# An extra 2-byte transposing load on the sync queue, with its own small SBUF tile and semaphore

A Trainium2 kernel in raw Bass, reviewed for correctness before it was run.

## The reference

~~~python
import numpy as np
import jax
import jax.numpy as jnp
def _softmax(x, axis=-1):
    return jax.nn.softmax(x, axis=axis)
def _gelu(x):
    return jax.nn.gelu(x, approximate=True)
def _silu(x):
    return jax.nn.silu(x)
def _sigmoid(x):
    return jax.nn.sigmoid(x)
def _layernorm(x, axis=-1, eps=1e-05):
    m = jnp.mean(x, axis=axis, keepdims=True)
    v = jnp.var(x, axis=axis, keepdims=True)
    return (x - m) / jnp.sqrt(v + eps)
def _scatter_add(tgt, idx, src, axis=0):
    return tgt.at[idx].add(src)
def _segment_sum(src, seg, n):
    return jax.ops.segment_sum(src, seg, n)
kernel_name = 'mk_adaln_attn_ffn_d1_seqx_r8_38d985'
def setup_inputs(seed: int=0):
    np.random.seed(seed)
    _w = jnp.asarray
    def _rec_inputs():
        import jax
        import jax.numpy as jnp
        _rk = jax.random.key(seed)
        x = -7.109e-05 + 0.9999 * jax.random.normal(jax.random.fold_in(_rk, 1), (128, 32, 512), jnp.float32)
        _lenS = 32 - jax.random.randint(jax.random.fold_in(_rk, 7), (128,), 0, max(1, 32 // 4) + 1, jnp.int32)
        _lenS2 = 32 - jax.random.randint(jax.random.fold_in(_rk, 8), (128,), 0, max(1, 32 // 4) + 1, jnp.int32)
        itok_B_0_15 = jax.random.randint(jax.random.fold_in(_rk, 11), (128,), 0, 16, jnp.int32)
        itok_B_3_7 = jax.random.randint(jax.random.fold_in(_rk, 12), (128,), 3, 8, jnp.int32)
        return (x, itok_B_0_15, itok_B_3_7)
    x, itok_B_0_15, itok_B_3_7 = _rec_inputs()
    def _L0_cond_setup():
        import jax, jax.numpy as jnp
        import numpy as np
        B, C, T = (64, 32, 512)
        S, D = (16, 32)
        key = jax.random.key(seed)
        k1, k2, k3 = jax.random.split(key, 3)
        x = jax.random.normal(k1, (B, C, T), dtype=jnp.float32)
        condition = jax.random.randint(k2, (B,), 0, S, dtype=jnp.int64)
        bound = float(np.sqrt(6.0 / C))
        weights = jax.random.uniform(k3, (S, C, D), dtype=jnp.float32, minval=-bound, maxval=bound)
        return {'x': x, 'condition': condition, 'weights': weights}
    _L0_cond_all = _L0_cond_setup()
    _L0_cond_in = {k: v for k, v in _L0_cond_all.items() if k in ('weights',)}
    del _L0_cond_all
    def _L0_attn_setup():
        import jax, jax.numpy as jnp
        import numpy as np
        import math
        D_MODEL = 512
        N_HEADS = 32
        HEAD_DIM = D_MODEL // N_HEADS
        CLIP_QKV = 8.0
        ALIBI_BIAS_MAX = 8
        LN_EPS = 1e-05
        def _alibi_slopes(total_num_heads: int, alibi_bias_max: int) -> jnp.ndarray:
            next_p2 = 2 ** math.ceil(math.log2(total_num_heads))
            m = jnp.arange(1, next_p2 + 1, dtype=jnp.float32) * (alibi_bias_max / next_p2)
            slopes = 1.0 / jnp.power(2.0, m)
            if next_p2 != total_num_heads:
                slopes = jnp.concatenate([slopes[1::2], slopes[::2]])[:total_num_heads]
            return slopes
        def _layer_norm(x, w, b):
            mu = jnp.mean(x, axis=-1, keepdims=True)
            var = jnp.var(x, axis=-1, keepdims=True)
            return (x - mu) * jax.lax.rsqrt(var + LN_EPS) * w + b
        key = jax.random.key(seed)
        k0, k1, k2 = jax.random.split(key, 3)
        B, S = (2, 256)
        return {'hidden_states': jax.random.normal(k0, (B, S, D_MODEL), dtype=jnp.float32), 'w_qkv': jax.random.normal(k1, (3 * D_MODEL, D_MODEL), dtype=jnp.float32) * 0.02, 'q_ln_w': jnp.ones((D_MODEL,), jnp.float32), 'q_ln_b': jnp.zeros((D_MODEL,), jnp.float32), 'k_ln_w': jnp.ones((D_MODEL,), jnp.float32), 'k_ln_b': jnp.zeros((D_MODEL,), jnp.float32), 'w_out': jax.random.normal(k2, (D_MODEL, D_MODEL), dtype=jnp.float32) * 0.02}
    _L0_attn_all = _L0_attn_setup()
    _L0_attn_in = {k: v for k, v in _L0_attn_all.items() if k in ('w_qkv', 'q_ln_w', 'q_ln_b', 'k_ln_w', 'k_ln_b', 'w_out')}
    del _L0_attn_all
    def _L0_cond2_setup():
        import jax, jax.numpy as jnp
        import numpy as np
        MAX_LORAS, OUT, IN = (8, 512, 512)
        B, S = (4, 256)
        key = jax.random.key(seed)
        k1, k2, k3 = jax.random.split(key, 3)
        x = jax.random.normal(k1, (B, S, IN), dtype=jnp.float32)
        weight = jax.random.normal(k2, (MAX_LORAS, OUT, IN), dtype=jnp.float32) * 0.02
        adapter_ids = jax.random.randint(k3, (B,), 0, MAX_LORAS, dtype=jnp.int32)
        return {'x': x, 'weight': weight, 'adapter_ids': adapter_ids}
    _L0_cond2_all = _L0_cond2_setup()
    _L0_cond2_in = {k: v for k, v in _L0_cond2_all.items() if k in ('weight',)}
    del _L0_cond2_all
    def _L0_ffn_setup():
        import jax, jax.numpy as jnp
        import numpy as np
        HID, INT, LAT, NE, K = (512, 1024, 256, 8, 2)
        LN_EPS = 1e-05
        def _layernorm(x, gamma, beta):
            mu = jnp.mean(x, axis=-1, keepdims=True)
            var = jnp.var(x, axis=-1, keepdims=True)
            return (x - mu) * jax.lax.rsqrt(var + LN_EPS) * gamma + beta
        key = jax.random.key(seed)
        ks = jax.random.split(key, 8)
        s = lambda d: 1.0 / np.sqrt(d)
        return {'hidden_states': jax.random.normal(ks[0], (4, 256, HID), jnp.float32), 'gate_w': jax.random.normal(ks[1], (HID, NE), jnp.float32) * s(HID), 'up_w': jax.random.normal(ks[2], (HID, INT), jnp.float32) * s(HID), 'down_w': jax.random.normal(ks[3], (INT, HID), jnp.float32) * s(INT), 'fc1_w': jax.random.normal(ks[4], (HID, LAT), jnp.float32) * s(HID), 'fc2_w': jax.random.normal(ks[5], (LAT, HID), jnp.float32) * s(LAT), 'expert_w': jax.random.normal(ks[6], (LAT, LAT), jnp.float32), 'ln_gamma': jnp.ones((HID,), jnp.float32), 'ln_beta': jnp.zeros((HID,), jnp.float32)}
    _L0_ffn_all = _L0_ffn_setup()
    _L0_ffn_in = {k: v for k, v in _L0_ffn_all.items() if k in ('gate_w', 'up_w', 'down_w', 'fc1_w', 'fc2_w', 'expert_w', 'ln_gamma', 'ln_beta')}
    del _L0_ffn_all
    return {'x': x, 'itok_B_0_15': itok_B_0_15, 'itok_B_3_7': itok_B_3_7, 'L0_cond_weights': _L0_cond_in['weights'], 'L0_attn_w_qkv': _L0_attn_in['w_qkv'], 'L0_attn_q_ln_w': _L0_attn_in['q_ln_w'], 'L0_attn_q_ln_b': _L0_attn_in['q_ln_b'], 'L0_attn_k_ln_w': _L0_attn_in['k_ln_w'], 'L0_attn_k_ln_b': _L0_attn_in['k_ln_b'], 'L0_attn_w_out': _L0_attn_in['w_out'], 'L0_cond2_weight': _L0_cond2_in['weight'], 'L0_ffn_gate_w': _L0_ffn_in['gate_w'], 'L0_ffn_up_w': _L0_ffn_in['up_w'], 'L0_ffn_down_w': _L0_ffn_in['down_w'], 'L0_ffn_fc1_w': _L0_ffn_in['fc1_w'], 'L0_ffn_fc2_w': _L0_ffn_in['fc2_w'], 'L0_ffn_expert_w': _L0_ffn_in['expert_w'], 'L0_ffn_ln_gamma': _L0_ffn_in['ln_gamma'], 'L0_ffn_ln_beta': _L0_ffn_in['ln_beta']}
def reference(x, itok_B_0_15, itok_B_3_7, L0_cond_weights, L0_attn_w_qkv, L0_attn_q_ln_w, L0_attn_q_ln_b, L0_attn_k_ln_w, L0_attn_k_ln_b, L0_attn_w_out, L0_cond2_weight, L0_ffn_gate_w, L0_ffn_up_w, L0_ffn_down_w, L0_ffn_fc1_w, L0_ffn_fc2_w, L0_ffn_expert_w, L0_ffn_ln_gamma, L0_ffn_ln_beta):
    import jax
    import jax.numpy as jnp
    def _L0_cond_ref(x, condition, weights):
        import jax, jax.numpy as jnp
        import numpy as np
        B, C, T = (64, 32, 512)
        S, D = (16, 32)
        W = weights[condition]
        return jnp.einsum('bct,bcd->bdt', x, W)
    def _L0_attn_ref(hidden_states, w_qkv, q_ln_w, q_ln_b, k_ln_w, k_ln_b, w_out):
        import jax, jax.numpy as jnp
        import numpy as np
        import math
        D_MODEL = 512
        N_HEADS = 32
        HEAD_DIM = D_MODEL // N_HEADS
        CLIP_QKV = 8.0
        ALIBI_BIAS_MAX = 8
        LN_EPS = 1e-05
        def _alibi_slopes(total_num_heads: int, alibi_bias_max: int) -> jnp.ndarray:
            next_p2 = 2 ** math.ceil(math.log2(total_num_heads))
            m = jnp.arange(1, next_p2 + 1, dtype=jnp.float32) * (alibi_bias_max / next_p2)
            slopes = 1.0 / jnp.power(2.0, m)
            if next_p2 != total_num_heads:
                slopes = jnp.concatenate([slopes[1::2], slopes[::2]])[:total_num_heads]
            return slopes
        def _layer_norm(x, w, b):
            mu = jnp.mean(x, axis=-1, keepdims=True)
            var = jnp.var(x, axis=-1, keepdims=True)
            return (x - mu) * jax.lax.rsqrt(var + LN_EPS) * w + b
        B, S, D = hidden_states.shape
        qkv = jnp.einsum('bsd,ed->bse', hidden_states, w_qkv)
        qkv = jnp.clip(qkv, -CLIP_QKV, CLIP_QKV)
        q, k, v = jnp.split(qkv, 3, axis=-1)
        q = _layer_norm(q, q_ln_w, q_ln_b)
        k = _layer_norm(k, k_ln_w, k_ln_b)
        q = q.reshape(B, S, N_HEADS, HEAD_DIM)
        k = k.reshape(B, S, N_HEADS, HEAD_DIM)
        v = v.reshape(B, S, N_HEADS, HEAD_DIM)
        scale = HEAD_DIM ** (-0.5)
        scores = jnp.einsum('bqhd,bkhd->bhqk', q, k) * scale
        pos = jnp.arange(S)
        rel = pos[None, :] - pos[:, None]
        slopes = _alibi_slopes(N_HEADS, ALIBI_BIAS_MAX)
        bias = slopes[:, None, None] * rel.astype(jnp.float32)
        causal = rel <= 0
        scores = jnp.where(causal[None, None], scores + bias[None], -jnp.inf)
        probs = jax.nn.softmax(scores, axis=-1)
        attn = jnp.einsum('bhqk,bkhd->bqhd', probs, v).reshape(B, S, D)
        return jnp.einsum('bsd,ed->bse', attn, w_out)
    def _L0_cond2_ref(x, weight, adapter_ids):
        import jax, jax.numpy as jnp
        import numpy as np
        MAX_LORAS, OUT, IN = (8, 512, 512)
        B, S = (4, 256)
        w = weight[adapter_ids]
        return jnp.einsum('bsi,boi->bso', x, w)
    def _L0_ffn_ref(hidden_states, gate_w, up_w, down_w, fc1_w, fc2_w, expert_w, ln_gamma, ln_beta):
        import jax, jax.numpy as jnp
        import numpy as np
        HID, INT, LAT, NE, K = (512, 1024, 256, 8, 2)
        LN_EPS = 1e-05
        def _layernorm(x, gamma, beta):
            mu = jnp.mean(x, axis=-1, keepdims=True)
            var = jnp.var(x, axis=-1, keepdims=True)
            return (x - mu) * jax.lax.rsqrt(var + LN_EPS) * gamma + beta
        logits = jnp.einsum('bsh,he->bse', hidden_states, gate_w)
        routing_weights, selected_experts = jax.lax.top_k(logits, K)
        h = jax.nn.relu(jnp.einsum('bsh,hi->bsi', hidden_states, up_w)) ** 2
        shared_out = jnp.einsum('bsi,ih->bsh', h, down_w)
        x_latent = jnp.einsum('bsh,hl->bsl', hidden_states, fc1_w)
        expert_out = jnp.einsum('bsl,lm->bsm', x_latent, expert_w)
        moe_out = expert_out * jnp.sum(routing_weights, axis=-1, keepdims=True)
        routed_out = jnp.einsum('bsl,lh->bsh', moe_out, fc2_w)
        return _layernorm(shared_out + routed_out, ln_gamma, ln_beta)
    x = x + _L0_attn_ref(_L0_cond_ref(x, itok_B_0_15, L0_cond_weights), L0_attn_w_qkv, L0_attn_q_ln_w, L0_attn_q_ln_b, L0_attn_k_ln_w, L0_attn_k_ln_b, L0_attn_w_out)
    x = x + _L0_ffn_ref(_L0_cond2_ref(x, L0_cond2_weight, itok_B_3_7), L0_ffn_gate_w, L0_ffn_up_w, L0_ffn_down_w, L0_ffn_fc1_w, L0_ffn_fc2_w, L0_ffn_expert_w, L0_ffn_ln_gamma, L0_ffn_ln_beta)
    return x
_drawn_inputs = setup_inputs
def setup_inputs(seed=0):
    import zlib
    import numpy as np
    out = dict(_drawn_inputs(seed))
    spreads = {'L0_attn_q_ln_w': (1.0, 0.6),
     'L0_attn_q_ln_b': (0.0, 0.548),
     'L0_attn_k_ln_w': (1.0, 0.574),
     'L0_attn_k_ln_b': (0.0, 0.8),
     'L0_ffn_ln_gamma': (1.0, 0.2),
     'L0_ffn_ln_beta': (0.0, 0.1)}
    factors = {}
    for name, (base, spread) in spreads.items():
        noise = np.random.default_rng([zlib.crc32(name.encode()), seed]).standard_normal(out[name].shape)
        drawn = base * np.exp(spread * noise) if base else spread * noise
        out[name] = jnp.asarray(drawn.astype(out[name].dtype))
    for name, factor in factors.items():
        out[name] = (out[name] * factor).astype(out[name].dtype)
    return out
~~~

## The kernel before

This version passed the check below.

Parts that the change does not touch are left out, as marked.

~~~python
from contextlib import ExitStack
import numpy as np
import concourse.bass as bass
from concourse import mybir
F32 = mybir.dt.float32
F32R = mybir.dt.float32r
BF16 = mybir.dt.bfloat16
I32 = mybir.dt.int32
ALU = mybir.AluOpType
ACT = mybir.ActivationFunctionType
AX = mybir.AxisListType
P = 128
BATCHES, SEQ, DM = 128, 32, 512
TOKENS = BATCHES * SEQ
BPT = P // SEQ
TILES = TOKENS // P
KC = DM // P
HEADS, HD = 32, 16
HPC = P // HD
HG = HEADS // BPT
ROWS = 2
HPR = HPC // ROWS
RP = P // ROWS
VD = HD + 1
VW = BPT * VD
STYLES = 16
ADAPTERS = 8
SLOTS = (BATCHES + ADAPTERS * (BPT - 1)) // BPT
INNER = 1024
FC = INNER // P
LAT = 256
LC = LAT // P
EXPERTS = 8
GROUP = 4
GROUPS = TILES // GROUP
UP_CHUNKS = KC * INNER // DM
ROUTE_CHUNKS = KC
CHUNKS = UP_CHUNKS + ROUTE_CHUNKS + FC
CLIP = 8.0
SCALE = HD ** -0.5
EPS = 1e-5
MASKED = -1e30
ABSENT = 2.0 ** 17
C_BIAS = 0
C_IDENT = C_BIAS + HEADS * SEQ
C_WMASK = C_IDENT + P
C_ROW = C_WMASK + P
C_SLOT = C_ROW + P
C_VAL = C_SLOT + SLOTS * BPT
C_COL = C_VAL + SEQ
C_PMOD = C_COL + 1
C_POW = C_PMOD + 1
C_SIZE = C_POW + 2
def head_order():
    n = np.arange(HEADS).reshape(KC, ROWS, HPR)
    return n.transpose(1, 0, 2).reshape(-1)
def feature_order():
    c, r, d, h = np.meshgrid(np.arange(KC), np.arange(ROWS), np.arange(HD), np.arange(HPR), indexing="ij")
    return ((c * HPC + r * HPR + h) * HD + d).reshape(-1)
def constants():
    p = np.arange(P)
    q = p % SEQ
    c = np.zeros((P, C_SIZE), np.float32)
    m = np.arange(1, HEADS + 1, dtype=np.float32) * np.float32(8 / HEADS)
    slopes = (np.float32(1.0) / np.power(np.float32(2.0), m)).astype(np.float32)
    rel = (np.arange(SEQ)[None, :] - q[:, None]).astype(np.float32)
    bias = slopes[head_order()][None, :, None] * rel[:, None, :]
    c[:, C_BIAS:C_IDENT] = np.where(rel[:, None, :] <= 0, bias, np.float32(MASKED)).reshape(P, -1)
    c[:, C_IDENT:C_WMASK] = np.eye(P)
    own = p[:, None] // SEQ == np.arange(BPT)[None, :]
    c[:, C_WMASK:C_ROW] = np.repeat(own, SEQ, axis=1)
    c[:, C_ROW:C_SLOT] = p[None, :]
    c[:, C_SLOT:C_VAL] = np.arange(SLOTS * BPT)[None, :]
    c[:, C_VAL:C_COL] = (SEQ * p - ABSENT)[:, None]
    c[:, C_COL] = p
    c[:, C_PMOD] = q
    c[:, C_POW:C_POW + 2] = -0.5
    return c
def program(nc, x, style_ids, adapter_ids, style_w, wqkv, wo, qk_ln, w2, w_up, w_down, fc1t, expert,
            fc2, gate, ffn_ln, consts, out):
    x1_rows = nc.dram_tensor("x1_rows", [TOKENS, DM], F32, kind="Internal").ap()
    y_rows = nc.dram_tensor("y_rows", [TOKENS, DM], F32, kind="Internal").ap()
    route_rows = nc.dram_tensor("route_rows", [P, KC, DM], F32, kind="Internal").ap()
    ffn_parts = [nc.dram_tensor(f"ffn_{n}", [CHUNKS, P, DM], F32, kind="Internal").ap() for n in ("high", "low")]
    top = ExitStack()
    def tiles_in(stack):
        def sb(name, shape, dt=F32):
            return stack.enter_context(nc.sbuf_tensor(name, shape, dt))
        return sb
    sb = tiles_in(top)
    def psum(name, shape, dt=F32):
        return top.enter_context(nc.psum_tensor(name, shape, dt))
    def sem(name):
        return top.enter_context(nc.semaphore(name))
    cst = sb("cst", [P, C_SIZE])
    ident = cst[:, C_IDENT:C_WMASK]
    bias = cst[:, C_BIAS:C_IDENT].rearrange("p (h k) -> p h k", h=HEADS)
    qkln = sb("qkln", [P, 4 * KC])
    slot_rows = sb("slot_rows", [P, SLOTS], I32)
    slot_adapter = sb("slot_adapter", [1, SLOTS], I32)
    bank = [psum(f"bank{i}", [P, DM]) for i in range(2, 8)]
    pair = psum("pair", [P, 2, DM])
    B2, B3, B4, B5, B6, B7 = (b[:, :] for b in bank)
    tile_rows = sb("tile_rows", [P, TILES], I32)
    style_idx = sb("style_idx", [P, TILES], I32)
    gate_raw = sb("gate_raw", [P, KC, EXPERTS])
    gate_hl = sb("gate_hl", [P, KC, 2, EXPERTS], F32R)
    early = ExitStack()
    esb = tiles_in(early)
    fc1_sb = esb("fc1_sb", [P, LC, DM])
    fc2_sb = esb("fc2_sb", [P, LC, DM])
    latT = esb("latT", [P, LC, DM])
    ex_sb = esb("ex_sb", [P, LC, LAT])
    early.close()
    loaded = ExitStack()
    w2t = tiles_in(loaded)("w2t", [P, KC, DM])
    loaded.close()
    w2_lo = sb("w2_lo", [P, KC, DM], F32R)
    w2_hi = sb("w2_hi", [P, KC, DM], F32R)
    xgT_hi = sb("xgT_hi", [P, DM], F32R)
    xgT_lo = sb("xgT_lo", [P, DM], F32R)
    xg = [sb(f"xg{i}", [P, DM]) for i in range(2)]
    ys = [sb(f"ys{i}", [P, DM]) for i in range(2)]
    XR, VR = 8, 5
    att = ExitStack()
    asb = tiles_in(att)
    wqkv_hi = asb("wqkv_hi", [P, 3, KC, DM], F32R)
    wqkv_lo = asb("wqkv_lo", [P, 3, KC, DM], F32R)
    h_hi = [asb(f"h_hi{i}", [P, KC, P], F32R) for i in range(2)]
    h_lo = [asb(f"h_lo{i}", [P, KC, P], F32R) for i in range(2)]
    xt = [asb(f"xt{i}", [P, DM]) for i in range(4)]
    qn = [asb(f"qn{i}", [P, DM]) for i in range(2)]
    kn = [asb(f"kn{i}", [P, DM]) for i in range(2)]
    style_rows = [asb(f"style_rows{i}", [P, SEQ]) for i in range(XR)]
    style_bd = [asb(f"style_bd{i}", [P, BPT, SEQ]) for i in range(2)]
    vf = [asb(f"vf{i}", [P, DM]) for i in range(2)]
    q_hi = asb("q_hi", [P, KC, P], BF16)
    q_lo = asb("q_lo", [P, KC, P], BF16)
    wo_hi = asb("wo_hi", [P, BPT, DM], F32R)
    wo_lo = asb("wo_lo", [P, BPT, DM], F32R)
    v_hl = [asb(f"v_hl{i}", [P, 2, HEADS, VD], BF16) for i in range(VR)]
    prep = ExitStack()
    psb = tiles_in(prep)
    stage = [psb(f"stage{i}", [P, KC, DM]) for i in range(4)]
    ids_row = psb("ids_row", [P, BATCHES], I32)
    ids_col = psb("ids_col", [P, 1], I32)
    style_col = psb("style_col", [P, 1], I32)
    idr = psb("idr", [P, BATCHES])
    idc = psb("idc", [P, 1])
    stylec = psb("stylec", [P, 1])
    keyr = psb("keyr", [P, BATCHES])
    keyc = psb("keyc", [P, 1])
    before = psb("before", [P, BATCHES])
    after = psb("after", [P, BATCHES])
    same = psb("same", [P, BATCHES])
    rank = psb("rank", [P, 1])
    sorted_row = psb("sorted_row", [P, 1])
    at_rank = psb("at_rank", [P, BATCHES])
    style_of = psb("style_of", [P, SEQ])
    row_of = psb("row_of", [P, SEQ])
    within = psb("within", [P, 1])
    within_i = psb("within_i", [P, 1], I32)
    place_i = psb("place_i", [P, 1], I32)
    place = psb("place", [P, 1])
    first = psb("first", [P, 1])
    earlier = psb("earlier", [P, 1])
    slot_no = psb("slot_no", [P, 1])
    column = psb("column", [P, 1])
    onehot = psb("onehot", [P, SLOTS * BPT])
    scaled = psb("scaled", [P, TILES])
    table_f = [psb(f"table_f{i}", [P, SLOTS]) for i in range(4)]
    prep.close()
    k_hl = asb("k_hl", [P, 2, KC * P], BF16)
    probsT = asb("probsT", [P, HEADS * SEQ])
    kx = asb("kx", [P, HPR, 2, KC * P], BF16)
    probs = asb("probs", [P, HEADS, SEQ])
    xt += [asb(f"xt{i}", [P, DM]) for i in (4, 5)]
    vx = asb("vx", [P, BPT, 2, HEADS, VD], BF16)
    p_hi = asb("p_hi", [P, HEADS * SEQ], BF16)
    p_lo = asb("p_lo", [P, HEADS * SEQ], BF16)
    xt.append(asb("xt6", [P, DM]))
    stats = [asb(f"stats{i}", [P, 2, 6]) for i in range(2)]
    mean_var = [asb(f"mean_var{i}", [P, 2, 2]) for i in range(2)]
    var_eps = [asb(f"var_eps{i}", [P, 2]) for i in range(2)]
    neg_mean = [asb(f"neg_mean{i}", [P, 2]) for i in range(2)]
    rstd = [asb(f"rstd{i}", [P, 2]) for i in range(2)]
    shift = [asb(f"shift{i}", [P, 2]) for i in range(2)]
    row_max = asb("row_max", [P, HEADS])
    recip = asb("recip", [P, 2, 4, BPT])
    on = asb("on", [P, BPT, HG, HD])
    o_hi = asb("o_hi", [P, BPT, P], F32R)
    o_lo = asb("o_lo", [P, BPT, P], F32R)
    xt.append(asb("xt7", [P, DM]))
    x1t = [asb(f"x1t{i}", [P, DM]) for i in range(2)]
    att.close()
    TOK = GROUP * P
    u_hi, u_lo = [None] * FC, [None] * FC
    def u_tiles(chunks, parts=("u_hi", "u_lo")):
        for f in chunks:
            for n in parts:
                {"u_hi": u_hi, "u_lo": u_lo}[n][f] = sb(f"{n}{f}", [P, TOK], F32R)
    up_hi = sb("up_hi", [P, UP_CHUNKS, DM], F32R)
    u_tiles(range(4), ("u_hi",))
    up_lo = sb("up_lo", [P, UP_CHUNKS, DM], F32R)
    u_tiles(range(4), ("u_lo",))
    yt = sb("yt", [P, GROUP, DM])
    yT_hi, yT_lo = [sb("yT_hi0", [P, KC, TOK], F32R)], [sb("yT_lo0", [P, KC, TOK], F32R)]
    act = [sb(f"act{i}", [P, TOK]) for i in range(2)]
    u_tiles([4])
    yT_hi.append(sb("yT_hi1", [P, KC, TOK], F32R))
    yT_lo.append(sb("yT_lo1", [P, KC, TOK], F32R))
    route_hi = sb("route_hi", [P, ROUTE_CHUNKS, DM], F32R)
    route_lo = sb("route_lo", [P, ROUTE_CHUNKS, DM], F32R)
    sb("pad", [P, 160])
    down_hi = sb("down_hi", [P, FC, DM], F32R)
    down_lo = sb("down_lo", [P, FC, DM], F32R)
    u_tiles(range(5, FC))
    gates = sb("gates", [2 * EXPERTS, TOK])
    gates_t = sb("gates_t", [P, GROUP, 2 * EXPERTS])
    logits = sb("logits", [P, GROUP, EXPERTS])
    best = sb("best", [P, GROUP, 8])
    weight = [sb(f"weight{i}", [P, GROUP]) for i in range(2)]
    fstats = sb("fstats", [P, 6])
    fmv = [sb(f"fmv{i}", [P, 2]) for i in range(2)]
    fve = [sb(f"fve{i}", [P, 1]) for i in range(2)]
    frstd = [sb(f"frstd{i}", [P, 1]) for i in range(2)]
    first_y = ExitStack()
    yt_first = tiles_in(first_y)("yt_first", [P, GROUP, DM])
    first_y.close()
    total = [sb(f"total{i}", [P, DM]) for i in range(2)]
    ot = [sb(f"ot{i}", [P, DM]) for i in range(2)]
    rounding = ExitStack()
    rsb = tiles_in(rounding)
    w_low = rsb("w_low", [P, DM], F32R)
    w_high = rsb("w_high", [P, DM], F32R)
    rounding.close()
    last_k = ExitStack()
    k_last = tiles_in(last_k)("k_last", [P, 2, KC * P], BF16)
    last_k.close()
    x1g = [sb(f"x1g{i}", [P, DM]) for i in range(2)]
    w_raw = x1g[0]
    lnw = cst[:, C_BIAS:C_IDENT].rearrange("p (a n) -> p a n", a=2)
    route_f = [ys[0], ys[1], total[0], total[1]]
    s_cst, s_ids, s_masks, s_qkln = sem("s_cst"), sem("s_ids"), sem("s_masks"), sem("s_qkln")
    s_fc1, s_fc2, s_lat, s_latc = sem("s_fc1"), sem("s_fc2"), sem("s_lat"), sem("s_latc")
    s_route, s_routec, s_kept = sem("s_route"), sem("s_routec"), sem("s_kept")
    s_stage = [sem(f"s_stage{i}") for i in range(4)]
    s_whi, s_wlo = sem("s_whi"), sem("s_wlo")
    s_t = sem("s_t")
    s_tp = sem("s_tp")
    s_tables = sem("s_tables")
    STEP_AT_RANK, STEP_FIRST, STEP_ONEHOT = 9, 21, 24
    a_x = [sem(f"a_load{i}") for i in range(XR)]
    a_store = [sem(f"a_store{i}") for i in range(2)]
    names = ("style", "h", "hhi", "hlo", "pq", "pk", "pv", "cq", "ck", "bn", "aggr", "eps", "neg", "rstd", "shift",
             "qn", "kn", "tq", "tk", "qT", "kT", "qhi", "qlo", "khi", "klo", "kx", "cv", "vhi",
             "vlo", "vx", "s", "sb", "max", "sub", "exp", "pT", "phi", "plo", "o", "rec",
             "on", "ot", "ohi", "olo", "r", "x1", "ones", "zero")
    A = {n: sem(f"a_{n}") for n in names}
    PER = {"bn": 2, "sb": 2, "on": 2, "kx": 16 * HPR, "vx": 16 * BPT}
    T = TILES
    LAG = 6
    LAST = T - LAG - 1
    EARLY = 5
    def slot_up(m):
        return LAST + 1 + 2 * m
    def slot_down(m):
        return LAST + 2 + 2 * m
    def upto(e, name, i):
        if i >= 0:
            e.wait_ge(A[name], PER.get(name, 1) * (i + 1))
    r_raw, r_high, r_bank, r_low, r_kept = (sem(f"r_{n}") for n in ("raw", "high", "bank", "low", "kept"))
    m_gate, m_ghi, m_glo = sem("m_gate"), sem("m_ghi"), sem("m_glo")
    m_up, m_route, m_down = sem("m_up"), sem("m_route"), sem("m_down")
    d_zero, d_w2, d_x = sem("d_zero"), sem("d_w2"), [sem("d_x0"), sem("d_x1")]
    d_y = [sem("d_y0"), sem("d_y1")]
    d_t, d_tc, d_tl, d_m, d_mc = sem("d_t"), sem("d_tc"), sem("d_tl"), sem("d_m"), sem("d_mc")
    d_whi, d_wlo = sem("d_whi"), sem("d_wlo")
    f_ln, f_y = sem("f_ln"), sem("f_y")
    f_x1 = [sem(f"f_res{i}") for i in range(2)]
    f_out = [sem(f"f_out{i}") for i in range(2)]
    fn = ("t", "hi", "lo", "g", "gc", "gt", "gtc", "log", "best", "w", "u", "relu", "act", "uhi", "ulo", "rp", "dr", "route",
          "tot", "bn", "aggr", "eps", "rstd", "gam", "bet", "res")
    S = {n: sem(f"f_{n}_") for n in fn}
    def turned(m, c):
        return (B4, B5)[c % 2] if m else (B4, B6, B5, B3)[c]
    def rows_of(m):
        return yt if m else yt_first
    def first_up(m):
        return 0 if m else EARLY
    def turns(m, f):
        if m:
            return (f - 2,) if 0 <= f - 2 < KC else ()
        return {5: (0,), 6: (1,), 7: (2, 3)}[f]
    def slot_at(m):
        return (1, 3) if m else (5, 6)
    def last_slot(m):
        return min((BPT * GROUP * (m + 1) - 1 + (ADAPTERS - 1) * (BPT - 1)) // BPT, SLOTS - 1)
    with nc.Block() as block:
        @block.sync
        def _(e):
            e.dma_start(cst[:, C_WMASK:C_SIZE], consts[:, C_WMASK:C_SIZE]).then_inc(s_cst, 16)
            for dst, src in ((ids_row[:, :], adapter_ids.broadcast_to([P, BATCHES])),
                             (ids_col[:, :], adapter_ids.rearrange("o b -> b o")),
                             (style_col[:, :], style_ids.rearrange("o b -> b o"))):
                e.dma_start(dst, src).then_inc(s_ids, 16)
            for dst, src in ((ex_sb, expert), (fc1_sb, fc1t)):
                e.dma_start(dst[:, :, :], src).then_inc(s_fc1, 16)
            def load_stage(n):
                e.dma_start(stage[n][:, :, :], wqkv[:, n] if n < 3 else wo).then_inc(s_stage[n], 16)
            load_stage(0)
            e.dma_start(fc2_sb[:, :, :], fc2).then_inc(s_fc2, 16)
            load_stage(1)
            e.wait_ge(a_x[0], 32)
            load_stage(2)
            e.dma_start(qkln[:, :], qk_ln).then_inc(s_qkln, 16)
            e.dma_start(cst[:, 0:C_WMASK], consts[:, 0:C_WMASK]).then_inc(s_masks, 16)
            load_stage(3)
            for c in range(KC):
                e.wait_ge(s_routec, c + 1)
                e.dma_start(route_rows[:, c, :], route_f[c][:, :]).then_inc(s_kept, 16)
            e.dma_start(gate_raw[:, :, :], gate).then_inc(m_gate, 16)
            e.wait_ge(s_tables, 2)
            e.wait_ge(s_route, KC)
            def load_w2(s):
                if s:
                    e.wait_ge(d_m, s)
                adapter = e.value_load(slot_adapter[0:1, s:s + 1], min_val=0, max_val=ADAPTERS - 1)
                e.dma_start(w2t[:, :, :].rearrange("p (o c) n -> p o (c n)", o=1),
                            w2[:, bass.ds(adapter, 1), :]).then_inc(d_w2, 16)
            def load_chunk(n):
                if n:
                    e.wait_ge(r_kept, 32 * n)
                if n < UP_CHUNKS:
                    half = DM * (n % 2)
                    src = w_up[:, n // 2, half:half + DM]
                elif n < UP_CHUNKS + ROUTE_CHUNKS:
                    e.wait_ge(s_kept, 16 * KC)
                    src = route_rows[:, n - UP_CHUNKS, :]
                else:
                    src = w_down[:, n - UP_CHUNKS - ROUTE_CHUNKS, :]
                e.dma_start(w_raw[:, :], src).then_inc(r_raw, 16)
            def keep_chunk(n):
                e.wait_ge(r_high, n + 1)
                e.dma_start(ffn_parts[0][n], w_high[:, :].bitcast(F32)).then_inc(r_kept, 16)
                e.wait_ge(r_low, n + 1)
                e.dma_start(ffn_parts[1][n], w_low[:, :].bitcast(F32)).then_inc(r_kept, 16)
            def load_y(m):
                rows = slice(TOK * m, TOK * m + TOK)
                if m == 0:
                    e.wait_ge(s_kept, 16 * KC)
                elif m == 1:
                    upto(e, "pv", T - 1)
                else:
                    e.wait_ge(S["t"], KC * m)
                for s in (last_slot(m) - 1, last_slot(m)):
                    e.wait_ge(d_y[s % 2], 16 * (s // 2 + 1))
                e.dma_start(rows_of(m)[:, :, :], y_rows[rows, :].rearrange("(t p) n -> p t n", p=P)).then_inc(f_y, 16)
            def load_x1(n):
                if n >= 2:
                    e.wait_ge(S["res"], n - 1)
                e.dma_start(x1g[n % 2][:, :], x1_rows[P * n:P * n + P, :]).then_inc(f_x1[n % 2], 16)
            def spread_k(t):
                upto(e, "khi", t)
                upto(e, "klo", t)
                upto(e, "s", t - 1)
                src = k_hl if t < T - 1 else k_last
                for h in range(HPR):
                    e.dma_start(kx[h::HPR, h, :, :], src[h::HPR, :, :]).then_inc(A["kx"], 16)
            def spread_v(t):
                upto(e, "vhi", t)
                upto(e, "vlo", t)
                upto(e, "o", t - 1)
                for b in range(BPT):
                    rows = slice(SEQ * b, SEQ * b + SEQ)
                    e.dma_start(vx[rows, b, :, :, :], v_hl[t % VR][rows, :, :, :]).then_inc(A["vx"], 16)
            def store_x1(t):
                upto(e, "x1", t)
                e.dma_start(x1_rows[P * t:P * t + P, :], x1t[t % 2][:, :]).then_inc(a_store[t % 2], 16)
            for i in range(T):
                if i >= LAG - 1:
                    store_x1(i - 5)
                if i == 2:
                    e.wait_ge(A["ones"], 2 * VR)
                    e.wait_ge(A["zero"], 2)
                if i >= 2:
                    spread_k(i - 2)
                if 0 <= i - 4 < CHUNKS:
                    load_chunk(i - 4)
                if i >= 3:
                    spread_v(i - 3)
                if i == T - 4:
                    load_y(0)
                if i == T - 1:
                    load_y(1)
                if i >= LAG - 1:
                    load_w2(i - LAG + 1)
                if 0 <= i - 4 < CHUNKS:
                    keep_chunk(i - 4)
            spread_k(T - 2)
            store_x1(T - 5)
            spread_v(T - 3)
            spread_k(T - 1)
            spread_v(T - 2)
            store_x1(T - 4)
            store_x1(T - 3)
            spread_v(T - 1)
            upto(e, "sb", T - 1)
            e.dma_start(cst[:, C_BIAS:C_IDENT], ffn_ln.broadcast_to([P, 2 * DM])).then_inc(f_ln, 16)
            store_x1(T - 2)
            store_x1(T - 1)
            for m in range(GROUPS):
                if m == 0:
                    for n in range(2):
                        e.wait_ge(a_store[n], 16 * (T // 2))
                    e.wait_ge(r_kept, 32 * CHUNKS)
                    upto(e, "kx", T - 1)
                for n in range(GROUP * m, GROUP * m + 2):
                    load_x1(n)
                if slot_down(m) < SLOTS:
                    load_w2(slot_down(m))
                if slot_up(m + 1) < SLOTS:
                    load_w2(slot_up(m + 1))
                load_x1(GROUP * m + 2)
                load_x1(GROUP * m + 3)
                if m + 2 < GROUPS:
                    load_y(m + 2)
        @block.tensor
        def _(e):
            def style(t):
                e.wait_ge(a_x[t % XR], 32 * (t // XR + 1))
                upto(e, "style", t)
                if t > LAG + 1:
                    e.wait_ge(d_tl, t - LAG - 1)
                upto(e, "hlo", t - 1)
                for c in range(KC):
                    m = e.matmul(B7[:, P * c:P * c + P], xt[t % XR][:, P * c:P * c + P],
                                 style_bd[t % 2][:, :, :].rearrange("p j d -> p (j d)"), start=True, stop=True)
                m.then_inc(A["h"], 1)
            def project(t, n, into, name):
                upto(e, "hlo", t)
                e.wait_ge(s_wlo, n + 1)
                hi, lo = h_hi[t % 2], h_lo[t % 2]
                for c in range(KC):
                    for k, (a, b) in enumerate(((hi, wqkv_hi), (hi, wqkv_lo), (lo, wqkv_hi))):
                        m = e.matmul(into, a[:, c, :], b[:, n, c, :], start=(c == 0 and k == 0),
                                     stop=(c == KC - 1 and k == 2))
                m.then_inc(A[name], 1)
            def values(t, half):
                if half == 0:
                    upto(e, "phi", t)
                    upto(e, "plo", t)
                    upto(e, "vx", t)
                    upto(e, "sb", min(t + 1, T - 1))
                    if t == T - 1:
                        upto(e, "on", t - 1)
                for g in range(HG // 2 * half, HG // 2 * half + HG // 2):
                    dst = pair[:, g // 4, VW * (g % 4):VW * (g % 4) + VW]
                    for k, (a, n) in enumerate(((p_hi, 0), (p_lo, 0), (p_hi, 1))):
                        for j in range(BPT):
                            h = BPT * g + j
                            m = e.matmul(dst[SEQ * j:SEQ * j + SEQ, :], a[:, SEQ * h:SEQ * h + SEQ],
                                         vx[:, :, n, h, :], start=(k == 0), stop=(k == 2),
                                         skip_group_check=True)
                if half:
                    m.then_inc(A["o"], 1)
            def turn_values(t):
                upto(e, "on", t)
                upto(e, "olo", t - 1)
                if t:
                    e.wait_ge(r_low, min(t, CHUNKS))
                for b in range(BPT):
                    m = e.transpose(B4[:, P * b:P * b + P],
                                    on[:, b, :, :].rearrange("p g d -> p (g d)"), ident)
                m.then_inc(A["ot"], 1)
            def out_project(t):
                upto(e, "olo", t)
                e.wait_ge(s_wlo, 4)
                upto(e, "x1", t - 1)
                for j in range(BPT):
                    for k, (a, b) in enumerate(((o_hi, wo_hi), (o_hi, wo_lo), (o_lo, wo_hi))):
                        m = e.matmul(B6, a[:, j, :], b[:, j, :], start=(j == 0 and k == 0),
                                     stop=(j == BPT - 1 and k == 2))
                m.then_inc(A["r"], 1)
            def turn_qk(t, src, done, into, name):
                upto(e, done, t)
                e.wait_ge(s_masks, 16)
                for c in range(KC):
                    m = e.transpose(into[:, P * c:P * c + P], src[:, P * c:P * c + P], ident)
                m.then_inc(A[name], 1)
            def scores(t, half):
                if half == 0:
                    for n in ("qhi", "qlo", "kx"):
                        upto(e, n, t)
                    upto(e, "on", t - 2)
                for c in range(KC // 2 * half, KC // 2 * half + KC // 2):
                    for k, (a, n) in enumerate(((q_hi, 0), (q_lo, 0), (q_hi, 1))):
                        for j in range(BPT):
                            q = slice(SEQ * j, SEQ * j + SEQ)
                            for g in range(ROWS):
                                rows = slice(RP * g, RP * g + RP)
                                m = e.matmul(pair[q, g, P * c:P * c + P], a[rows, c, q],
                                             kx[rows, :, n, P * c + SEQ * j:P * c + SEQ * j + SEQ],
                                             start=(k == 0), stop=(k == 2), skip_group_check=True)
                if half:
                    m.then_inc(A["s"], 1)
            def turn_slot(s, into):
                e.wait_ge(d_x[s % 2], 16 * (s // 2 + 1))
                if s <= LAST:
                    upto(e, "hlo", min(s + LAG + 1, T - 1))
                for c in range(KC):
# ... lines 512 to 614 left out
            for j in range(BPT):
                q = slice(SEQ * j, SEQ * j + SEQ)
                e.matmul(B2[q, 0:TILES], cst[:, C_VAL:C_COL], at_rank[:, j::BPT], start=True, stop=True)
                m = e.matmul(B3[q, 0:TILES], style_of[:, :], at_rank[:, j::BPT], start=True, stop=True)
            m.then_inc(s_tp, 1)
            latent()
            e.wait_ge(s_t, STEP_FIRST)
            e.matmul(B4[:, 0:1], after[:, :], first[:, :], start=True, stop=True).then_inc(s_tp, 1)
            make_route(0)
            style(0)
            e.wait_ge(s_t, STEP_ONEHOT)
            for j in range(BPT):
                e.matmul(B5[SEQ * j:SEQ * j + SEQ, 0:SLOTS], row_of[:, :], onehot[:, j::BPT],
                         start=True, stop=True)
            e.matmul(B6[0:1, 0:SLOTS], idc[:, :], onehot[:, 0::BPT], start=True, stop=True) \
                .then_inc(s_tp, 1)
            make_route(1)
# ... lines 632 to 1423 left out
def kernel(x, itok_B_0_15, itok_B_3_7, L0_cond_weights, L0_attn_w_qkv, L0_attn_q_ln_w, L0_attn_q_ln_b,
# ... lines 1425 to 1457 left out
    aps = {n: nc.dram_tensor(f"in_{n}", v.shape, mybir.dt.from_np(v.dtype), kind="ExternalInput").ap()
           for n, v in arrays.items()}
    aps["out"] = nc.dram_tensor("out", (TOKENS, DM), F32, kind="ExternalOutput").ap()
# ... lines 1461 to 1464 left out
~~~

## The change

The version tries the hardware DMA transpose inside the existing kernel. A 64 by 64 block of fp32 `x` is viewed as 64 by 128 bf16 and loaded transposed into a new [128, 64] bf16 tile, `dmy`, from the sync queue near the start. The tile and its semaphore `s_dmy` are private. The rest of the computation keeps its code and order.

~~~diff
--- before.py
+++ after.py
@@ -116,8 +116,9 @@
     w2t = tiles_in(loaded)("w2t", [P, KC, DM])
     loaded.close()
     w2_lo = sb("w2_lo", [P, KC, DM], F32R)
     w2_hi = sb("w2_hi", [P, KC, DM], F32R)
+    dmy = sb("dmy", [P, 64], BF16)
     xgT_hi = sb("xgT_hi", [P, DM], F32R)
     xgT_lo = sb("xgT_lo", [P, DM], F32R)
     xg = [sb(f"xg{i}", [P, DM]) for i in range(2)]
     ys = [sb(f"ys{i}", [P, DM]) for i in range(2)]
@@ -307,8 +308,10 @@
             for dst, src in ((ex_sb, expert), (fc1_sb, fc1t)):
                 e.dma_start(dst[:, :, :], src).then_inc(s_fc1, 16)
             def load_stage(n):
                 e.dma_start(stage[n][:, :, :], wqkv[:, n] if n < 3 else wo).then_inc(s_stage[n], 16)
+            s_dmy = sem("s_dmy")
+            e.dma_start(dmy[:, :], x[0:64, 0:64].bitcast(BF16), transpose=True).then_inc(s_dmy, 16)
             load_stage(0)
             e.dma_start(fc2_sb[:, :, :], fc2).then_inc(s_fc2, 16)
             load_stage(1)
             e.wait_ge(a_x[0], 32)
~~~

## The check

The check is the build for the chip, then a run in the instruction-level simulator with its race detector on. The run must end, and the outputs must be finite and agree with the reference within bounds. The ways it can end:

A. it passes
B. a data race: two accesses to the same memory (SBUF, PSUM or DRAM) that nothing orders, a PSUM bank conflict among them
C. a semaphore race: a wait that different increments can meet, or an increment or clear that is not ordered with a wait and can change what the wait sees
D. deadlock or hang: instructions wait on each other for ever, whether the build finds the cycle, the simulator stops, or the run times out
E. NaN or inf turns up in an output or on the way
F. wrong values: finite, but they differ from the reference by more than the check allows
G. a read of memory that was never written or still holds another tile's data, or an access out of bounds
H. the build refuses the kernel: no space, an operand or instruction that the hardware rules do not allow, or a check of the builder such as low-precision accumulation
I. the chip stops the program with an error

## The review, before the run

**Non-finite bit patterns (least trusted place).** `x[0:64, 0:64].bitcast(BF16)` splits each fp32 into two bf16 halves. The high halves are finite. The low halves are mantissa bits that look random, and a bf16 exponent of all ones has odds of 1/256. Over 4096 low halves, about 16 elements of `dmy` read as NaN or inf. No shown instruction reads `dmy`, so these values cannot reach `out`. They matter only if the simulator inspects the values that a DMA moves. The copy is bf16 to bf16, so the DMA does no arithmetic and no cast.

**Transpose rules.** The Trainium skill's "DMA: Bandwidth & Descriptors" page asks for issue from SP or ACT, a 2-byte dtype, an SBUF destination, a partition dimension that is a multiple of 16, and 32-byte alignment.
- The issuer is sync, both sides are bf16, and the destination is SBUF.
- The source has 64 rows of 128 elements, which is not below the 16 by 128 size that would need a fallback.
- The result is [128, 64], which equals `dmy`'s shape, provided `bitcast` doubles the last dimension. The visible `bitcast` use is F32R to F32 at equal size, so this form is new here and is the main build risk.
- `x` must be two-dimensional. The construction of `arrays` is not shown, but `out` is `(TOKENS, DM)` and the row tables count `SEQ * p`, so [4096, 512] is the natural shape.

**Transpose streams.** No other transposing DMA is visible, so there is no second stream in the shown code. The `e.transpose` calls shown run on the PE.

**SBUF aliasing.** The kernel overlays buffers by allocation order, so the insertion point matters.
- `early` holds 4096 + 4096 + 4096 + 2048 = 14336 bytes per partition from the point where `w2_lo` begins. `w2_lo` and `w2_hi` cover 16384 bytes.
- `dmy` follows `w2_hi`, so it lies beyond the early tiles and beyond `w2t`. It is never freed before `top`, so no later tile lands on it.
- `xgT_hi` and everything after it, including `att`, `prep`, the late weights, `yt_first`, `rounding` and `last_k`, move by the same 128 bytes. Every deliberate overlay keeps its relation: `up_lo` still begins where `wqkv_lo` does, and `down_hi` still begins where `kx` does.

**Capacity.** With tiles rounded to 32 bytes, the persistent part up to `ys` is about 36096 bytes. The attention stack ends near 195648. The late stack ends with `x1g` near 211616, which becomes 211744. The Trainium skill's "SBUF — State Buffer" page leaves 224 − 16, or about 208 KiB, so roughly 1 KiB remains. It is tight but fits. `dmy` starts near 23808, a multiple of 32, and the 128-byte shift preserves the alignment of later tiles.

**Races.** `dmy` has one writer and no reader. `x` is only read here, and nothing shown writes it. With no conflicting access, the missing wait leaves no unordered pair.

**Semaphores.** `s_dmy` receives one increment of 16 and has no wait, so no wait can be met by a wrong increment. The names in the listing come to about 134, below the 256 on the core, of which some are reserved. Creating `s_dmy` inside the block function goes through `top`, which still holds it. No existing semaphore count changes, and `s_stage`, `s_fc1` and `s_ids` keep their increments.

**Deadlock.** The sync queue gains one DMA that waits on nothing, placed before `load_stage(0)`. Later waits such as `e.wait_ge(a_x[0], 32)` do not depend on it. The cost is a small delay to the first weight load.

**Values and uninitialised reads.** The source is a fully written external input. No arithmetic, PSUM bank or operand changes, so the output should match the version before.

Chances: A 0.62, B 0.02, C 0.01, D 0.01, E 0.14, F 0.01, G 0.02, H 0.16, I 0.01.

Forecast: A

## The result

The version produced NaN or inf.

~~~text
NonfiniteError: in_x has 19 nan elements, 0.23193359375%
~~~

## The repair

A later version passed the same check. Against the failing version:

~~~diff
--- before.py
+++ after.py
@@ -111,19 +111,19 @@
     fc2_sb = esb("fc2_sb", [P, LC, DM])
     latT = esb("latT", [P, LC, DM])
     ex_sb = esb("ex_sb", [P, LC, LAT])
     early.close()
     loaded = ExitStack()
     w2t = tiles_in(loaded)("w2t", [P, KC, DM])
     loaded.close()
     w2_lo = sb("w2_lo", [P, KC, DM], F32R)
     w2_hi = sb("w2_hi", [P, KC, DM], F32R)
-    dmy = sb("dmy", [P, 64], BF16)
+    dmy = sb("dmy", [P, 64], mybir.dt.uint16)
     xgT_hi = sb("xgT_hi", [P, DM], F32R)
     xgT_lo = sb("xgT_lo", [P, DM], F32R)
     xg = [sb(f"xg{i}", [P, DM]) for i in range(2)]
     ys = [sb(f"ys{i}", [P, DM]) for i in range(2)]
     XR, VR = 8, 5
     att = ExitStack()
     asb = tiles_in(att)
     wqkv_hi = asb("wqkv_hi", [P, 3, KC, DM], F32R)
     wqkv_lo = asb("wqkv_lo", [P, 3, KC, DM], F32R)
@@ -304,19 +304,19 @@
             for dst, src in ((ids_row[:, :], adapter_ids.broadcast_to([P, BATCHES])),
                              (ids_col[:, :], adapter_ids.rearrange("o b -> b o")),
                              (style_col[:, :], style_ids.rearrange("o b -> b o"))):
                 e.dma_start(dst, src).then_inc(s_ids, 16)
             for dst, src in ((ex_sb, expert), (fc1_sb, fc1t)):
                 e.dma_start(dst[:, :, :], src).then_inc(s_fc1, 16)
             def load_stage(n):
                 e.dma_start(stage[n][:, :, :], wqkv[:, n] if n < 3 else wo).then_inc(s_stage[n], 16)
             s_dmy = sem("s_dmy")
-            e.dma_start(dmy[:, :], x[0:64, 0:64].bitcast(BF16), transpose=True).then_inc(s_dmy, 16)
+            e.dma_start(dmy[:, :], x[0:64, 0:64].bitcast(mybir.dt.uint16), transpose=True).then_inc(s_dmy, 16)
             load_stage(0)
             e.dma_start(fc2_sb[:, :, :], fc2).then_inc(s_fc2, 16)
             load_stage(1)
             e.wait_ge(a_x[0], 32)
             load_stage(2)
             e.dma_start(qkln[:, :], qk_ln).then_inc(s_qkln, 16)
             e.dma_start(cst[:, 0:C_WMASK], consts[:, 0:C_WMASK]).then_inc(s_masks, 16)
             load_stage(3)
             for c in range(KC):
~~~

## Which parts matter

Each of these was run through the same check:

- only the part of the repair at lines 120 to 120 (from `dmy = sb("dmy", [P, 64], BF16)`) of the failing version: was refused by the build ("AssertionError: assertion failed: out_dtype == in_dtype /   line 1464, in kernel: program(nc, **aps) /   line 301, in program: @block.sync")
- only the part of the repair at lines 313 to 313 (from `e.dma_start(dmy[:, :], x[0:64, 0:64].bitcast(BF16), transpose=True).th`) of the failing version: was refused by the build ("AssertionError: assertion failed: out_dtype == in_dtype /   line 1464, in kernel: program(nc, **aps) /   line 301, in program: @block.sync")

## Why

The fault is in the one added DMA:

`e.dma_start(dmy[:, :], x[0:64, 0:64].bitcast(BF16), transpose=True).then_inc(s_dmy, 16)`

It labels raw fp32 storage as bf16 values. `x[0:64, 0:64]` is 64 × 64 fp32, so the view is 64 × 128 = 8192 bf16 elements, of which 4096 are high halves and 4096 low halves.

A high half carries the sign, the fp32 exponent and the top mantissa bits. It is finite because `x` is finite. A low half is bits 15 to 0 of the fp32 word, all of them mantissa. Read as bf16, bits 14 to 7 become the exponent. These bits look random, so the exponent is all ones about once in 256, which gives about 16 elements among 4096. Only one in 128 of those has a zero mantissa and reads as inf; the rest read as NaN.

The tool reports `in_x has 19 nan elements, 0.23193359375%`. 19 / 8192 is exactly 0.0023193359375, so the count was taken over this 64 × 128 bf16 view. The whole of `x` as fp32 would be 4096 × 512 elements, and 19 of those would be about 0.0009%. The name `in_x` comes from `nc.dram_tensor(f"in_{n}", ...)`, so the tensor named is the DMA's source in DRAM, not `dmy` and not `out`. The simulator therefore examined the values of the view that the DMA reads and stopped on them. No arithmetic took part.

The repair gives both ends a 16-bit integer type: `dmy = sb("dmy", [P, 64], mybir.dt.uint16)` and `x[0:64, 0:64].bitcast(mybir.dt.uint16)`. No uint16 pattern is a NaN or an inf, so the check has nothing to find. The element size, shape, transpose, queue and semaphore stay as they were.

Both lines are needed. Each alone was refused by the build with `assertion failed: out_dtype == in_dtype`. The line that removes the NaN reading is the source `bitcast`. The `dmy` declaration must follow it to keep the two types equal. No other line differs.

As to cure or silence: the repair changes the label, not the shape or size of what is moved. It is still the right statement of the transfer, because half an fp32 is a bit pattern and not a number. `dmy` appears only in its declaration and in this DMA. The lines left out are unchanged from a version that had no `dmy`, so no instruction reads the tile. The repaired version passed, and the failing one differs only in this type, so no wrong output is to be expected from it either, though its outputs were never compared.

The evidence does not settle whether the simulator checks every DMA source or only transposing ones. Nor does it show whether the check would also fire on inf alone.

## On a chip

Probably only the checker objects: the DMA is a 2-byte move with equal types on both sides, so it neither casts nor computes, and no instruction reads `dmy`. This rests on the Trainium skill's "DMA: Bandwidth & Descriptors" page, which describes the default DMA operation as a memcpy and the transpose as a reordering on the write side, and on the code. The same page names bf16 and fp16 as the 2-byte types of the transpose, so it does not cover the uint16 form of the repair, which the build accepted. Nothing shown was run on a chip.

## The review in hindsight

The review named the cause and chose another letter. It counted 4096 low halves, odds of 1/256 and "about 16 elements", against the 19 reported. It then set the suspicion aside with "They matter only if the simulator inspects the values that a DMA moves. The copy is bf16 to bf16, so the DMA does no arithmetic and no cast."

The quoted statements hold. The low weight on E, though, treats a transfer without arithmetic as unlikely to be checked for finiteness, and no line supports that. The argument from the missing reader of `dmy` protects `out`, but not the values on the way. By the review's own numbers the chance of no such pattern among 4096 is about e^-16, so once the DMA built, the outcome hung on the checker. That deserved far more than 0.14.

The code offered a warning: the printed `bitcast` in the earlier kernel goes from F32R to F32 at equal size. This change was the first shown to reinterpret fp32 bits as a float of another width.

The review rated that new `bitcast` as the main build risk. The figure 8192 shows that it built and doubled the last dimension as hoped. The checks of transpose shape, overlays, capacity and semaphores were not contradicted by the runs.

## What to carry to other kernels

When a DMA moves raw bits through a `bitcast`, check whether the new type can read those bits as NaN or inf. The low half of an fp32 whose low bits are random, taken as bf16, does so about once in 256, so a few thousand elements make it all but certain. Consider an integer type of the same width for such a move, check that the instruction takes that type on the chip, and change both ends together, since the build here refused a transposing DMA whose types differ. A tile that nobody reads is no protection, because the simulator stopped here on the DMA's source view.
